# A change to a kernel

A Trainium2 kernel in raw Bass. Each change is traced through the code before it is run; then its result is given, and at the end why.

## The inputs

From the reference program:

~~~python
kernel_name = 'mk_cond_seq_d4_seqx_r8_4514a8'
~~~

The reference program's inputs, by name, type and shape:

~~~text
x: float32 [32, 128, 144]
cond_1152: float32 [32, 144]
L0_cond_w_mod: float32 [144, 864]
L0_cond_b_mod: float32 [864]
L0_cond_w_qkv: float32 [144, 432]
L0_cond_b_qkv: float32 [432]
L0_cond_g_q: float32 [9]
L0_cond_g_k: float32 [9]
L0_cond_w_proj: float32 [144, 144]
L0_cond_b_proj: float32 [144]
L0_cond_w1: float32 [144, 576]
L0_cond_b1: float32 [576]
L0_cond_w2: float32 [576, 144]
L0_cond_b2: float32 [144]
L1_cond_P: float32 [144, 64]
L1_cond_W: float32 [2016, 144]
L1_cond_b: float32 [2016]
L2_cond_W_qkv: float32 [144, 432]
L2_cond_b_qkv: float32 [432]
L2_cond_W_proj: float32 [144, 144]
L2_cond_b_proj: float32 [144]
L2_cond_W_fc1: float32 [144, 576]
L2_cond_b_fc1: float32 [576]
L2_cond_W_fc2: float32 [576, 144]
L2_cond_b_fc2: float32 [144]
L2_cond_W_ada: float32 [144, 864]
L2_cond_b_ada: float32 [864]
L3_cond_w_adaln: float32 [144, 864]
L3_cond_b_adaln: float32 [864]
L3_cond_w_qkv: float32 [144, 432]
L3_cond_b_qkv: float32 [432]
L3_cond_w_proj: float32 [144, 144]
L3_cond_b_proj: float32 [144]
L3_cond_w_gate: float32 [144, 4]
L3_cond_w1: float32 [4, 144, 576]
L3_cond_b1: float32 [4, 576]
L3_cond_w2: float32 [4, 576, 144]
L3_cond_b2: float32 [4, 144]
~~~

## The kernel

This version passes the check below. Parts that the changes do not touch are left out, as marked.

~~~python
from collections import deque
from contextlib import ExitStack
import numpy as np
# ... lines 4 to 9 stand in the diff
AX = mybir.AxisListType
B, T, C, NH, HD, FF, D = 32, 128, 144, 16, 9, 576, 64
G = 4
NG = B // G
NPAIR = B // 2
NW = 3
S_SQ = 14
SCALE = HD ** -0.5
EPS = 1e-6
SEM_SPAN = 4000
SH_A, SC_A, G_A, SH_M, SC_M, G_M = range(6)
class I:
    @staticmethod
    def memset(*a, **k):
        return lambda e: e.memset(*a, **k)
    @staticmethod
    def tensor_scalar(*a, **k):
        return lambda e: e.tensor_scalar(*a, **k)
    @staticmethod
    def activation(*a, **k):
        return lambda e: e.activation(*a, **k)
# ... lines 31 to 40 left out
    def transpose(*a, **k):
        return lambda e: e.transpose(*a, **k)
# ... lines 43 to 55 left out
    def tensor_tensor(*a, **k):
        return lambda e: e.tensor_tensor(*a, **k)
# ... lines 58 to 61 left out
    def matmul(*a, **k):
        return lambda e: e.matmul(*a, **k)
    @staticmethod
    def copy(*a, **k):
        return lambda e: e.copy(*a, **k)
# ... lines 67 to 70 left out
    def tensor_copy(*a, **k):
        return lambda e: e.tensor_copy(*a, **k)
# ... lines 73 to 125 left out
class Ring:
    def __init__(self, banks):
        self.banks, self.free, self.n = banks, [[] for _ in banks], 0
    def take(self):
        while True:
            for _ in self.banks:
                i = self.n % len(self.banks)
                self.n += 1
                if self.free[i] is not None:
                    w, self.free[i] = self.free[i], None
                    return i, self.banks[i], w
            yield
    def give(self, i, *ops):
        self.free[i] = list(flat(ops))
def program(nc, a, out):
    q = Queues()
    st = ExitStack()
    with st:
        def sb(name, shape, dt=F32):
            return st.enter_context(nc.sbuf_tensor("s_" + name, shape, dt))
        def pst(name, shape, dt=F32):
            return st.enter_context(nc.psum_tensor("p_" + name, shape, dt))
        sems = {}
        def sem(name):
            if name not in sems:
                sems[name] = st.enter_context(nc.semaphore("m_" + name))
            return sems[name]
        PE = lambda f, *w: q.put("tensor", f, *w)
        DV = lambda f, *w: q.put("vector", f, *w)
        AC = lambda f, *w: q.put("scalar", f, *w)
        PO = lambda f, *w: q.put("gpsimd", f, *w)
        DMA = lambda o, i, *w: q.put("sync", I.dma_start(o, i), *w, dma=True)
        LAY = (0, 2, 3)
        NE = {0: 1, 2: 1, 3: 4}
# ... lines 160 to 195 stand in the diff
        CQ = [sb(f"CQ{i}", [128, 32, HD]) for i in range(NW)]
        CS2 = sb("CS2", [128, 32, HD])
        s32 = [sb(f"s32{i}", [128, 4, 32]) for i in range(NW)]
        VA = [sb(f"VA{i}", [128, NH, 32]) for i in range(NW)]
        KT = [sb(f"KT{i}", [128, 8, 128], BF) for i in range(NW)]
        QT = [sb(f"QT{i}", [128, 8, 128], BF) for i in range(NW)]
        MX = [sb(f"MX{i}", [128, 2, NH]) for i in range(NW)]
        Pm = [sb(f"Pm{i}", [128, 1024]) for i in range(4)]
        RP = Ring(Pm)
        OT = [sb(f"OT{i}", [128, 512]) for i in range(NW)]
        ON = [sb(f"ON{i}", [128, C]) for i in range(NW)]
# ... lines 207 to 235 stand in the diff
        SB = [pst(f"S{i}", [128, 1024]) for i in range(2)]
        bank = [pst(f"B{i}", [128, 512]) for i in range(4)]
        RS = Ring(SB)
        RA = Ring(bank[0:2])
        RM = Ring(bank[2:4])
        vsc = nc.dram_tensor("vscratch", (B, 4096), F32, kind="Internal").ap()
        d_cond = [DMA(condT1[:], a["condT"][0:128]), DMA(condT2[:], a["condT"][128:145])]
        d_mod = {}
        d_eye = DMA(eye[:], a["eye"])
        for j, l in enumerate((0,)):
            w = WM[j]
            d_mod[l] = [DMA(w[0][:, 0:864], a[f"mod{l}"][0:128]), DMA(w[1][:, 0:864], a[f"mod{l}"][128:145])]
        d_x = []
        xr = a["x"].rearrange("(g b) t c -> g t b c", b=G)
        d_x.append(DMA(X[:, 0:G, :], xr[0]))
# ... lines 251 to 258 stand in the diff
        for g in range(1, NG):
# ... lines 260 to 268 stand in the diff
            m2 = PO(I.memset(KA[i][:], 0.0))
            m3 = PO(I.memset(VA[i][:], 0.0))
            cst.append([m1,
# ... lines 272 to 279 stand in the diff
        sil = []
        for cT, ex, sT, n, dd in ((condT1, ex1, sT1, 128, d_cond[0]), (condT2, ex2, sT2, 16, d_cond[1])):
            o = AC(I.activation(ex[0:n, :], cT[0:n, :], ACT.Exp, scale=-1.0), dd)
            o = DV(I.tensor_scalar(ex[0:n, :], ex[0:n, :], 1.0, None, ALU.add), o)
            o = DV(I.reciprocal(ex[0:n, :], ex[0:n, :]), o)
# ... lines 285 to 291 stand in the diff
                PE(I.matmul(bk[0:32, 0:432], sT1[:, :], w[0][:, 432 * hf:432 * hf + 432],
                                                    start=True, stop=False), fr, sil, dw)
                m = PE(I.matmul(bk[0:32, 0:432], sT2[:, :], w[1][:, 432 * hf:432 * hf + 432],
                                                        start=False, stop=True))
                c = AC(I.copy(mr[:, 432 * hf:432 * hf + 432], bk[0:32, 0:432]), m, rwait)
# ... lines 297 to 311 stand in the diff
            mod_t[l] = [s1, s2]
            yield
            last = []
            for k, kind in enumerate((G_A, G_M)):
                src = mr[:, C * kind:C * kind + C]
                dst = [MS[l][32 * j:32 * j + 32, C * k:C * k + C] for j in range(3)]
                h = DV(I.tensor_copy(dst[0], src), cp)
                r = DV(I.tensor_tensor(src, src, dst[0], ALU.subtract), h)
                m = DV(I.tensor_copy(dst[1], src), r)
                mm = DV(I.tensor_copy(JK[0:32, :], dst[1]), m, jk_free[0])
                r = DV(I.tensor_tensor(src, src, JK[0:32, :], ALU.subtract), mm)
                jk_free[0] = r
                last.append(DV(I.tensor_copy(dst[2], src), r))
            mod_s[l] = last
            yield
        jk_free = [None]
# ... lines 328 to 337 stand in the diff
            for i, b in enumerate(bs):
                o = DV(I.bn_stats(ST[p][:, i, :], X[:, b, :]), xw[b], st_free[p])
                st_ops.append(DV(I.bn_aggr(MV[p][:, i, :], ST[p][:, i, :]), o))
            o = DV(I.tensor_scalar(VE[p][:, 0, :], MV[p][:, :, 1], EPS, None, ALU.add), st_ops, ve_free[p])
            o = PO(I.tensor_tensor(VE[p][:, 1, :], VE[p][:, 0, :], half[:, 0:G], ALU.pow), o, d_half)
            yield
# ... lines 344 to 412 stand in the diff
                    m, abuf["VA"][p], c0[2])
            if l == 0:
                x3 = bk[:, 0:288].rearrange("p (h d) -> p h d", d=HD)
                s = s32[p]
                o = DV(I.tensor_reduce(s[:, 0, :], x3, AX.X, ALU.add), m, cv, abuf["s32"][p])
                o = DV(I.tensor_scalar(s[:, 1, :], s[:, 0, :], 1.0 / HD, None, ALU.mult), o)
                cc = DV(I.tensor_tensor(CQ[p][:, :, :], x3, s[:, 1, :].unsqueeze(2).to_broadcast([128, 32, HD]),
                                                  ALU.subtract), o, abuf["CQ"][p], cv)
                o = DV(I.tensor_tensor(CS2[:], CQ[p][:], CQ[p][:], ALU.mult), cc, cs2_free[0])
                o = DV(I.tensor_reduce(s[:, 0, :], CS2[:], AX.X, ALU.add), o)
# ... lines 423 to 432 left out
                src = CQ[p][:].rearrange("p (w h) d -> p w h d", w=2)
            else:
                src = bk[:, 0:288].rearrange("p (w h d) -> p w h d", w=2, d=HD)
# ... lines 436 to 442 left out
            rq = DV(I.tensor_tensor(R[:, 0], src[:, 0], qs[:, :, 0, :], ALU.subtract), hk, abuf["RQ"][p])
# ... lines 444 to 521 left out
            for h in range(NH):
                w, hh = h // 8, h % 8
                col = 512 * (h % 2) + 128 * (hh // 2)
                m = PE(I.matmul(
                    bo[32 * (h % 4):32 * (h % 4) + 32, 128 * (h // 4):128 * (h // 4) + 128],
                    VA[p][:, h, :], ph[w][1][:, col:col + 128], start=True, stop=True),
                    fro, ex[w], cv)
                if h == 7:
                    RP.give(ph[0][0], m)
                    yield
            RP.give(ph[1][0], m)
            abuf["VA"][p] = m
# ... lines 534 to 539 stand in the diff
            abuf["OT"][p] = m
            o3 = bd_[:, :].rearrange("p (h s) -> p h s", s=32)
            r = DV(I.reciprocal(RD[p][:, :], o3[:, :, HD]), m, abuf["ON"][p])
            n = DV(I.tensor_tensor(ON[p][:].rearrange("p (h d) -> p h d", d=HD), o3[:, :, 0:HD],
                                   RD[p][:].unsqueeze(2).to_broadcast([128, NH, HD]), ALU.mult), r)
            RA.give(kd, n)
            yield
            kt, bt, frt = yield from RA.take()
            PE(I.transpose(bt[:, 0:128], ON[p][:, 0:128], eye[:, :]), frt, n)
            m = PE(I.transpose(bt[0:16, 128:256], ON[p][:, 128:144], eye[:, :]))
            abuf["ON"][p] = m
            c1 = DV(I.tensor_copy(OF[p][0][:, :], bt[:, 0:128]), m, abuf["OF"][p])
            c2 = AC(I.copy(OF[p][1][0:16, :], bt[0:16, 128:256]), c1, abuf["OF"][p], ones_o[p])
            RA.give(kt, c1, c2)
            yield
            ky, by, fry = yield from RA.take()
# ... lines 556 to 563 stand in the diff
            xw[b], xr_[b] = xx, []
# ... lines 565 to 589 stand in the diff
                                                 ALU.subtract), mx)
                exq = AC(I.activation(R(3), R(2), ACT.Exp), d)
                r3 = lambda j: rt3[:, j, :].rearrange("p (b e f) -> p b e f", b=4, e=4)
                le = R2(0).unsqueeze(3).to_broadcast([128, 4, 4, 4])
                lf = R2(0).unsqueeze(2).to_broadcast([128, 4, 4, 4])
                g1 = DV(I.tensor_tensor(r3(0), lf, le, ALU.is_gt), o)
                g2 = DV(I.tensor_tensor(r3(1), lf, le, ALU.is_equal), o)
                g2 = DV(I.tensor_tensor(rt3[:, 1, :], rt3[:, 1, :], ltm[:], ALU.mult), g2, d_ltm)
                g2 = DV(I.tensor_tensor(rt3[:, 0, :], rt3[:, 0, :], rt3[:, 1, :], ALU.add), g1, g2)
                g2 = DV(I.tensor_reduce(R2(4), r3(0), AX.X, ALU.add), g2)
                g2 = DV(I.tensor_scalar(R(4), R(4), 1.5, None, ALU.is_lt), g2)
                g2 = DV(I.tensor_tensor(R(5), R(4), R(3), ALU.mult), g2, exq)
                s = DV(I.tensor_reduce(rt[:, 6, 0:4], R2(5), AX.X, ALU.add), g2)
                s = DV(I.reciprocal(rt[:, 7, 0:4], rt[:, 6, 0:4]), s)
                s = DV(I.tensor_tensor(R2(8), R2(5), rt[:, 7, 0:4].unsqueeze(2).to_broadcast([128, 4, 4]),
                                                 ALU.mult), s)
                cw = [s]
                yield
            acc = [None] * G
            for x in range(NE[l]):
                ev = []
# ... lines 611 to 621 stand in the diff
                            H[0:n, c, :], bk[0:n, :], ACT.Identity, bias=bias), m, h_free[0])
                    else:
                        o = DV(I.tensor_scalar(
                            H[0:n, c, :], bk[0:n, :], bias, None, ALU.add), m, h_free[0])
                    RM.give(k, o)
                    ev.append(o)
                    yield
                if x == NE[l] - 1:
                    xtm_free[0] = [m]
                a1 = AC(I.activation(H[:, 0:4, :], H[:, 0:4, :], ACT.Gelu_apprx_tanh), ev)
# ... lines 632 to 637 stand in the diff
                        for c in range(5):
                            n = 128 if c < 4 else 65
                            m = PE(I.matmul(
                                bk[:, 256 * i2:256 * i2 + C], H[0:n, c, 128 * i:128 * i + 128], w2[l][0:n, 5 * x + c, :],
                                start=(c == 0), stop=(c == 4)), fr, a2, ones_h)
                        if i2 == 0:
# ... lines 644 to 650 stand in the diff
                            i = 2 * hf + i2
# ... lines 652 to 661 stand in the diff
                        RM.give(k, os)
# ... lines 663 to 673 stand in the diff
                        xx = PO(I.tensor_tensor(X[:, bs, :], X[:, bs, :], TYM[:], ALU.add), y, ws)
                        tym_free[0] = xx
                        for b in range(bs.start, bs.stop):
# ... lines 677 to 685 stand in the diff
        rt_free = [None]
        outs = []
        u_ready = []
        def qr():
            w1 = list(d_qr)
            w2_ = [d_qr[1]]
            for k in range(D):
                n = C - k
                i, bk, fr = yield from RM.take()
                m = PE(I.matmul(bk[:, 0:n], eye[:, k:k + 1].to_broadcast([128, 128]),
# ... lines 696 to 715 left out
                w1 = [DV(I.scalar_tensor_tensor(T1[:, k:C], VS[:, 0:n], sc[:, 8:9], T1[:, k:C],
# ... lines 717 to 727 left out
            i, bk, fr = yield from RM.take()
# ... lines 729 to 738 left out
        cs_ready = []
        def rot():
            wr = []
            stg = [None, None]
            for n in range(8):
# ... lines 744 to 747 left out
                i, bk, fr = yield from RM.take()
# ... lines 749 to 764 left out
            for n in range(4):
                i, bk, fr = yield from RM.take()
# ... lines 767 to 790 left out
            for n in range(4):
                r = slice(4 * n, 4 * n + 4)
                i, bk, fr = yield from RM.take()
# ... lines 794 to 796 left out
                bv = bk[:, :].rearrange("p (a b) -> p a b", a=4)[:, :, 0:64]
# ... lines 798 to 803 left out
            for n in range(4):
# ... lines 805 to 809 left out
                i, bk, fr = yield from RM.take()
# ... lines 811 to 814 left out
                bv = bk[:, :].rearrange("p (a b) -> p a b", a=4)[:, :, 0:64]
# ... lines 816 to 824 left out
                i, bk, fr = yield from RM.take()
# ... lines 826 to 829 left out
                bv = bk[:, :].rearrange("p (a b) -> p a b", a=4)[:, :, 0:64]
# ... lines 831 to 835 left out
            for k in range(S_SQ):
                nxt = []
                for n in range(4):
                    r = slice(4 * n, 4 * n + 4)
                    i, bk, fr = yield from RM.take()
# ... lines 841 to 844 left out
                    bv = bk[:, :].rearrange("p (a b) -> p a b", a=4)
                    c = AC(I.mul(Cc[:, r, :], bv[:, :, 0:64], -2.0), m)
                    o = DV(I.tensor_tensor(HS[:, r, :], S[:, r, :], bv[:, :, 64:128],
                                                                 ALU.subtract), m, c)
                    RM.give(i, c, o)
                    s = DV(I.tensor_scalar(S[:, r, :], HS[:, r, :], 2.0, None, ALU.mult), o)
                    nxt.append([c, s] + (spread(n, HS, 2.0, o, m) if k < S_SQ - 1 else []))
                    yield
                fin = nxt
            o = []
            for n in range(4):
# ... lines 856 to 875 stand in the diff
            k, bk, fr = yield from RM.take()
            for i in (0, 2, 1, 3):
                b = G * g + i
                r = 64 * (b % 2)
                m = PE(I.matmul(
                    bk[r:r + 64, 128 * i:128 * i + 128], HS[r:r + 64, b // 2, :], ZT[r:r + 64, 128 * i:128 * i + 128],
                    start=True, stop=True), fr, z, cs_ready)
            zt_free[0] = m
            wv = []
# ... lines 885 to 889 left out
            for t in range(2):
                k, bk, fr = yield from RM.take()
                for i2 in range(2):
                    i = 2 * i2 + t
                    m = PE(I.matmul(bk[:, 256 * i2:256 * i2 + C],
                                              WZ[64 * t:64 * t + 64, 128 * i:128 * i + 128], UT[64 * t:64 * t + 64, :],
                                              start=True, stop=True), fr, wv)
                bs = range(G * g + t, G * g + G, 2)
                xv = X[:, G * g + t:G * g + G:2, :]
                yv = bk[:, :].rearrange("p (i c) -> p i c", i=2)[:, :, 0:C]
                o = DV(I.tensor_tensor(xv, xv, yv, ALU.add), m, [xr_[b] for b in bs])
                RM.give(k, o)
                for b in bs:
# ... lines 903 to 915 stand in the diff
            RP.give(i, q.q["tensor"][-1])
        h_free[0] = [mod_s[0], mod_s[3], ones_h]
        done = set()
        pj, aj, mj = deque(), deque(), deque()
        for l in LAY:
            for g in range(NG):
                need = {0: set(), 2: {("r", g)}, 3: {("m", 2, g)}}[l]
                prev = {("a", LAY[LAY.index(l) - (g < 2)], b) for b in range(G * ((g - 2) % NG), G * ((g - 2) % NG) + G)} \
                    if (l, g) > (0, 1) else set()
                gfree = {("m", LAY[LAY.index(l) - (g < 2)], (g - 2) % NG)} if (l, g) > (0, 1) else set()
# ... lines 926 to 935 left out
        def advance(kind, jobs, width, gap=0):
# ... lines 937 to 944 left out
            while len(act) < width and jobs and jobs[0][1] <= done and (not act or act[-1][2] >= gap):
                name, _, make = jobs.popleft()
# ... lines 947 to 967 left out
def layout(inputs):
# ... lines 969 to 971 left out
    a["condT"] = np.concatenate([g["cond_1152"].T, np.ones((1, B), f)], 0)
    def rows(w, b):
        return np.concatenate([w, b[None, :]], 0)
    names = {0: ("L0_cond_", "w_mod", "b_mod", "w_qkv", "b_qkv", "w_proj", "b_proj", "w1", "b1", "w2", "b2"),
             2: ("L2_cond_", "W_ada", "b_ada", "W_qkv", "b_qkv", "W_proj", "b_proj", "W_fc1", "b_fc1", "W_fc2", "b_fc2"),
             3: ("L3_cond_", "w_adaln", "b_adaln", "w_qkv", "b_qkv", "w_proj", "b_proj", "w1", "b1", "w2", "b2")}
    for l, (pre, *ns) in names.items():
        wm, bm, wq, bq, wp, bp, w1, b1, w2, b2 = (g[pre + n] for n in ns)
        a[f"mod{l}"] = rows(wm, bm)
        if l != 3:
# ... lines 982 to 991 stand in the diff
        ww[:, 4, 64] = b2
        bb = np.zeros((n, 5, 128), f)
        bb[:, 0:4] = b1[:, 0:512].reshape(n, 4, 128)
        bb[:, 4, 0:64] = b1[:, 512:576]
        a[f"pack{l}"] = np.concatenate([ww.reshape(n * 5, 128, C).transpose(1, 0, 2).reshape(128, -1),
                                        bb.reshape(n * 5, 128).T], 1)
    a["gqk"] = np.concatenate([np.tile(g["L0_cond_g_q"], NH), np.tile(g["L0_cond_g_k"], NH)])[None, :]
    qr1 = np.zeros((128, C), f)
    qr1[0:D] = g["L1_cond_P"].T
# ... lines 1001 to 1030 left out
~~~

## The check

Each version is built for the chip and then run in the instruction-level simulator with its race detector on. The run must end, and the outputs must be finite and agree with the reference within bounds. A version can fail by a data race, a semaphore race, a deadlock, NaN or inf, wrong values, a read of memory that it has not written, or a refusal by the build. The simulator fills memory that was never written with NaN and refuses most reads of bytes that still belong to an earlier tile. The race detector takes semaphore waits and drains, with what follows from them, as order. Queue order serves between TensorE's matmuls and transposes, except in the row-tile case below; on another engine it does not order a compute instruction's write after an earlier compute instruction's read, whatever the distance. It also counts as data races, when nothing orders them, two engines on one PSUM bank and 32-partition quadrant, reads included; two matmuls from different row tiles of one tiling mode into one bank and quadrant; and two Pool instructions in which different Q7 cores both read or both write the same 16 partitions, the cores being counted from each operand's start partition. A wait on an engine's compute instruction covers its earlier compute instructions. Most reads of SBUF or PSUM bytes last written under another tensor's name are refused, padding included.

## Change 1, to the kernel above

~~~diff
--- before.py
+++ after.py
@@ -4,6 +4,7 @@
 import concourse.bass as bass
 from concourse import mybir
 F32 = mybir.dt.float32
+F32R = mybir.dt.float32r
 BF = mybir.dt.bfloat16
 ALU = mybir.AluOpType
 ACT = mybir.ActivationFunctionType
@@ -160,36 +161,56 @@
         X = sb("X", [128, B, C])
         eye = sb("eye", [128, 128])
         eyeb = sb("eyeb", [128, 128], BF)
-        eye2 = sb("eye2", [128, 64])
         e3 = sb("e3", [96, 32], BF)
-        e3f = sb("e3f", [96, 32])
         ltm = sb("ltm", [128, 64])
         half = sb("half", [128, 32])
-        gqk = sb("gqk", [128, 32, HD])
-        wq1, wq2, wp, w11, w12, b1, w2, wg = {}, {}, {}, {}, {}, {}, {}, {}
-        mainA, mainB, packC = {}, {}, {}
+        WH, WL, WS, wp, packC, packP, w2, b1 = {}, {}, {}, {}, {}, {}, {}, {}
+        WCOLS = {l: 432 + NE[l] * FF + 80 for l in LAY}
+        PC = C + 4
         for l in LAY:
             n = NE[l]
-            wm = 432 + n * FF + C + (4 if l == 3 else 0)
             if l == 2:
-                mainA[l], mainB[l], packC[l] = mainA[0], mainB[0], packC[0]
+                packC[l], packP[l] = packC[0], packP[0]
             else:
-                mainA[l] = sb(f"mA{l}", [128, wm])
-                mainB[l] = sb(f"mB{l}", [32, wm])
-                packC[l] = sb(f"pC{l}", [128, n * 720 + n * 5])
-            wq1[l], wq2[l] = mainA[l][:, 0:432], mainB[l][0:17, 0:432]
-            w11[l] = mainA[l][:, 432:432 + n * FF]
-            w12[l] = mainB[l][0:16, 432:432 + n * FF]
-            wp[l] = mainA[l][:, 432 + n * FF:576 + n * FF], mainB[l][0:17, 432 + n * FF:576 + n * FF]
-            w2[l] = packC[l][:, 0:n * 720].rearrange("p (k c) -> p k c", c=C)
-            b1[l] = packC[l][:, n * 720:]
-        wg1, wg2 = mainA[3][:, 576 + 4 * FF:], mainB[3][0:16, 576 + 4 * FF:]
+                if l == 0:
+                    packC[l] = sb("pC0", [128, 725])
+                packP[l] = (sb(f"pP1{l}", [128, PC]), sb(f"pP2{l}", [17, PC]))
+            wp[l] = packP[l][0][:, 0:C], packP[l][1][:, 0:C]
+            if l != 3:
+                w2[l] = packC[l][:, 0:720].rearrange("p (k c) -> p k c", c=C)
+                b1[l] = packC[l][:, 720:]
+        wg1, wg2 = packP[3][0][:, C:PC], packP[3][1][0:16, C:PC]
+        with ExitStack() as early:
+            def eb(name, shape):
+                return early.enter_context(nc.sbuf_tensor("s_" + name, shape, F32))
+            SC = eb("SC", [128, NPAIR, 2, D])[:, :, :, :]
+            BD = eb("BD", [128, NPAIR, 128])[:, :, :]
+            BQ = eb("BQ", [128, 4, 128])[:, :, :]
+            ROT = [(eb(f"RW1{i}", [128, 512])[:, :], eb(f"RW2{i}", [17, 512])[:, :]) for i in range(2)]
+            VR = [eb(f"VR{i}", [32, 512])[:, :] for i in range(2)]
+            HS = eb("HS", [128, NPAIR, D])
+            MRS = [eb(f"MRS{i}", [32, 4, 80]) for i in range(2)]
+            condT1, condT2 = eb("cT1", [128, B]), eb("cT2", [17, B])
+            ex1, ex2 = eb("ex1", [128, B]), eb("ex2", [16, B])
+            sT1, sT2 = eb("sT1", [128, B]), eb("sT2", [17, B])
+            eye2, e3f, gqk = eb("eye2", [128, 64]), eb("e3f", [96, 32]), eb("gqk", [128, 32, HD])
+            U1, U2, UT = eb("U1", [128, 128]), eb("U2", [16, 128]), eb("UT", [128, C])
+            T1, T2 = eb("T1", [128, C]), eb("T2", [80, C])
+            VS, sc, JK = eb("VS", [128, C]), eb("scq", [128, 16]), eb("JK", [128, C])
+            ZT, WZ = eb("ZT", [128, 512]), eb("WZ", [128, 512])
+            Q2, Q3 = eb("Q2", [128, 4, D]), eb("Q3", [128, 4, D])
+        for l in (3, 0):
+            if l == 3:
+                packC[3] = sb("pC3", [128, 4 * 725])
+                w2[3] = packC[3][:, 0:2880].rearrange("p (k c) -> p k c", c=C)
+                b1[3] = packC[3][:, 2880:]
+            WH[l], WL[l] = sb(f"WH{l}", [128, WCOLS[l]], F32R), sb(f"WL{l}", [128, WCOLS[l]], F32R)
+            WS[l] = sb(f"WS{l}", [80, WCOLS[l]], F32R)
+        WH[2], WL[2], WS[2] = WH[0], WL[0], WS[0]
+        SG, SGS = sb("SG", [128, 2, 256]), sb("SGS", [80, 2, 256])
         MT1 = {l: sb(f"MT1{l}", [128, 4, B]) for l in LAY}
-        MT2 = {l: sb(f"MT2{l}", [16, 4, B]) for l in LAY}
+        MT2 = {l: sb(f"MT2{l}", [80, 4, B]) for l in LAY}
         MS = {l: sb(f"MS{l}", [96, 2 * C], BF) for l in LAY}
-        condT1, condT2 = sb("cT1", [128, B]), sb("cT2", [17, B])
-        ex1, ex2 = sb("ex1", [128, B]), sb("ex2", [16, B])
-        sT1, sT2 = sb("sT1", [128, B]), sb("sT2", [17, B])
         QA = [sb(f"QA{i}", [128, NH, 64], BF) for i in range(NW)]
         KA = [sb(f"KA{i}", [128, NH, 64], BF) for i in range(NW)]
         RQ = [sb(f"RQ{i}", [128, 2, NH, HD]) for i in range(NW)]
@@ -207,29 +228,20 @@
         RD = [sb(f"RD{i}", [128, NH]) for i in range(NW)]
         OF = [(sb(f"OF1{i}", [128, 128]), sb(f"OF2{i}", [17, 128])) for i in range(NW)]
         TY = [sb(f"TY{i}", [128, C]) for i in range(NW)]
-        Gt = [sb(f"Gt{i}", [128, G, 2 * C]) for i in range(2)]
-        XTA = [(sb(f"XA1{i}", [128, 512]), sb(f"XA2{i}", [17, 512])) for i in range(2)]
-        XTM = (sb("XM1", [128, 512]), sb("XM2", [17, 512]))
-        XH = [sb(f"XH{i}", [128, G, C]) for i in range(2)]
+        GA = [sb(f"GA{i}", [128, C]) for i in range(NW)]
+        GM = [sb(f"GM{i}", [128, 2, C]) for i in range(2)]
+        XTA = [tuple(sb(f"XA{n}{i}", [80 if n == "s" else 128, 512], F32R) for n in "hls") for i in range(2)]
+        XTM = tuple(sb(f"XM{n}", [80 if n == "s" else 128, 512], F32R) for n in "hls")
+        XF = [(sb(f"XF1{i}", [128, 512]), sb(f"XF2{i}", [80, 512])) for i in range(2)]
+        XH = [sb(f"XH{i}", [128, G, 208]) for i in range(2)]
         ST = [sb(f"ST{i}", [128, G, 6]) for i in range(2)]
         MV = [sb(f"MV{i}", [128, G, 2]) for i in range(2)]
         VE = [sb(f"VE{i}", [128, 2, G]) for i in range(2)]
         H = sb("H", [128, 5, 512])
         TYM = sb("TYM", [128, 2, C])
-        MA = sb("MA", [128, G, C])
+        MA = [CQ[n // 2][:].rearrange("p a b -> p (a b)")[:, C * (n % 2):C * (n % 2) + C] for n in range(4)]
         rt = sb("rt", [128, 12, 16])
         rt3 = sb("rt3", [128, 2, 64])
-        SC = packC[3][:, 0:2048].rearrange("p (a b c) -> p a b c", a=NPAIR, b=2)
-        BD = mainA[3][:, 0:2048].rearrange("p (a b) -> p a b", a=NPAIR)
-        BQ = sb("BQ", [128, 4, 128])[:, :, :]
-        ROT = [((packC, mainA)[i][3][:, 2048:2560], mainB[3][0:17, 512 * i:512 * i + 512]) for i in range(2)]
-        VR = [mainB[3][0:32, 1024 + 512 * i:1536 + 512 * i] for i in range(2)]
-        HS = sb("HS", [128, NPAIR, D])
-        U1, U2, UT = sb("U1", [128, 128]), sb("U2", [16, 128]), sb("UT", [128, C])
-        T1, T2 = sb("T1", [128, C]), sb("T2", [80, C])
-        VS, sc, JK = sb("VS", [128, C]), sb("scq", [128, 16]), sb("JK", [128, C])
-        ZT = sb("ZT", [128, 512])
-        WZ = sb("WZ", [128, 512])
         WM = [(Pm[2 * i][:, :], Pm[2 * i + 1][0:17, :]) for i in range(2)]
         MR = H[0:32, 0:2, :].rearrange("p a b -> p (a b)")[:, 0:864]
         MR2 = H[0:32, 2:4, :].rearrange("p a b -> p (a b)")[:, 0:864]
@@ -251,8 +263,7 @@
         d_eyeb = DV(I.tensor_copy(eyeb[:], eye[:]), d_eye)
         d_e3 = DV(I.tensor_copy(e3[:], e3f[:]), DMA(e3f[:], a["e3"]))
         d_half = DMA(half[:], a["half"])
-        d_w = {0: [DMA(mainA[0][:], a["main0"][0:128]), DMA(mainB[0][0:17, :], a["main0"][128:145]),
-                   DMA(packC[0][:], a["pack0"])]}
+        d_w = {}
         d_g = DMA(gqk[:], a["gqk"].rearrange("a (h d) -> a h d", d=HD).to_broadcast([128, 32, HD]))
         d_qr = [DMA(T1[:], a["qr1"]), DMA(T2[:], a["qr2"])]
         d_mod[2] = [DMA(WM[1][0][:, 0:864], a["mod2"][0:128]), DMA(WM[1][1][:, 0:864], a["mod2"][128:145])]
@@ -260,9 +271,22 @@
             d_x.append(DMA(X[:, G * g:G * g + G, :], xr[g]))
         d_eye2 = DMA(eye2[:], a["eye2"])
         d_ltm = DMA(ltm[:], a["ltm"])
+        sg_free = [None, None]
         def load_weights(l, *w):
-            d_w[l] = [DMA(mainA[l][:], a[f"main{l}"][0:128], w), DMA(mainB[l][0:17, :], a[f"main{l}"][128:145], w),
-                      DMA(packC[l][:], a[f"pack{l}"], w)]
+            ops = [DMA(packP[l][0][:], a[f"proj{l}"][0:128], w), DMA(packP[l][1][:], a[f"proj{l}"][128:145], w),
+                   DMA(packC[l][:], a[f"pack{l}"], w)]
+            for n, lo in enumerate(range(0, WCOLS[l], 256)):
+                k, r = n % 2, slice(lo, min(lo + 256, WCOLS[l]))
+                c = r.stop - lo
+                d1 = DMA(SG[:, k, 0:c], a[f"main{l}"][0:128, r], sg_free[k])
+                d2 = DMA(SGS[:, k, 0:c], a[f"mains{l}"][:, r], sg_free[k])
+                h1 = AC(I.copy(WH[l][:, r], SG[:, k, 0:c]), d1, w)
+                h2 = AC(I.copy(WS[l][:, r], SGS[:, k, 0:c]), d2, w)
+                l1 = DV(I.tensor_tensor(WL[l][:, r], SG[:, k, 0:c], WH[l][:, r].bitcast(F32), ALU.subtract), h1)
+                l2 = DV(I.tensor_tensor(WS[l][32:49, r], SGS[32:49, k, 0:c], WS[l][32:49, r].bitcast(F32), ALU.subtract), h2)
+                sg_free[k] = [h1, h2, l1, l2]
+                ops += [l1, l2, h2]
+            d_w[l] = ops
         cst = []
         for i in range(NW):
             m1 = PO(I.memset(QA[i][:], 0.0))
@@ -272,8 +296,11 @@
                         PO(I.memset(KA[i][:, :, 54:57], 1.0), m2),
                         PO(I.memset(VA[i][:, :, HD:HD + 1], 1.0), m3)])
         ones_o = [DV(I.memset(OF[i][1][:], 1.0)) for i in range(NW)]
-        ones_a = [DV(I.memset(XTA[i][1][:], 1.0)) for i in range(2)]
-        ones_m = DV(I.memset(XTM[1][:], 1.0))
+        z_xh = [PO(I.memset(XH[i][:], 0.0)) for i in range(2)]
+        z_mrs = []
+        for i in range(2):
+            o = DV(I.memset(MRS[i][:], 0.0))
+            z_mrs.append(DV(I.memset(MRS[i][:, 0:4:2, 16:49:32], 1.0), o))
         ones_h = None
         ones_s = DV(I.memset(sT2[:], 1.0))
         z_bd = PO(I.memset(BD, 0.0))
@@ -285,7 +312,7 @@
             sil.append(DV(I.tensor_tensor(sT[0:n, :], ex[0:n, :], cT[0:n, :], ALU.mult),
                           o, ones_s))
         mod_t, mod_s = {}, {}
-        def modulation(l, w, dw, mr, rwait):
+        def modulation(l, w, dw, mr, mrs, rwait):
             cp = []
             for hf in range(2):
                 i, bk, fr = yield from RM.take()
@@ -297,15 +324,19 @@
                 RM.give(i, c)
                 cp.append(c)
             yield
+            rs = []
+            for k, kind in enumerate((SH_A, SC_A, SH_M, SC_M)):
+                rs.append(DV(I.tensor_copy(mrs[:, k, :].rearrange("p (a c) -> p a c", c=16)[:, 0:5:2, :],
+                                           mr[:, C * kind + 128:C * kind + 144].unsqueeze(1).to_broadcast([32, 3, 16])),
+                             cp, z_mrs, rwait))
             i, bk, fr = yield from RM.take()
             for k, kind in enumerate((SH_A, SC_A, SH_M, SC_M)):
                 PE(I.transpose(bk[:, 64 * k:64 * k + 32], mr[:, C * kind:C * kind + 128],
                                                                 eye[0:32, 0:32]), fr, cp, d_eye)
-                t = PE(I.transpose(bk[0:16, 64 * k + 32:64 * k + 64],
-                                                                    mr[:, C * kind + 128:C * kind + 144], eye[0:32, 0:32]))
+                t = PE(I.transpose(bk[0:80, 64 * k + 32:64 * k + 64], mrs[:, k, :], eye[0:32, 0:32]), rs)
             bv = bk[:, 0:256].rearrange("p (k c) -> p k c", k=4)
             e1 = DV(I.tensor_copy(MT1[l][:, :, :], bv[:, :, 0:32]), t)
-            e2 = DV(I.tensor_copy(MT2[l][:, :, :], bv[0:16, :, 32:64]), t)
+            e2 = DV(I.tensor_copy(MT2[l][:, :, :], bv[0:80, :, 32:64]), t)
             s1 = DV(I.tensor_scalar(MT1[l][:, 1:4:2, :], MT1[l][:, 1:4:2, :], 1.0, None, ALU.add), e1)
             s2 = DV(I.tensor_scalar(MT2[l][:, 1:4:2, :], MT2[l][:, 1:4:2, :], 1.0, None, ALU.add), e2)
             RM.give(i, e1, e2)
@@ -328,10 +359,9 @@
         xw = [d_x[b // G] for b in range(B)]
         xr_ = [[] for _ in range(B)]
         xh_free = [None, None]
-        gt_ready, gt_free = {}, [None, None]
         xta_free, xta_ready = [[], []], {}
         xtm_free = [[]]
-        def norm_t(l, g, which, XT, xt_free, ring, keep, ones):
+        def norm_t(l, g, which, XT, xt_free, ring, keep):
             p = which
             bs = range(G * g, G * g + G)
             st_ops = []
@@ -344,69 +374,83 @@
             yield
             nz = []
             for i, b in enumerate(bs):
-                n = DV(I.tensor_scalar(XH[p][:, i, :], X[:, b, :], MV[p][:, i, 0:1],
-                                                           VE[p][:, 1, i:i + 1], ALU.subtract, ALU.mult), o, xh_free[p])
+                m_, r_ = MV[p][:, i, 0:1], VE[p][:, 1, i:i + 1]
+                n = DV(I.tensor_scalar(XH[p][:, i, 0:128], X[:, b, 0:128], m_, r_, ALU.subtract, ALU.mult), o, xh_free[p],
+                       z_xh[p])
+                n = DV(I.tensor_scalar(XH[p][:, i, 128:208].rearrange("p (a c) -> p a c", c=16)[:, 0:5:2, :],
+                                       X[:, b, 128:144].unsqueeze(1).to_broadcast([128, 3, 16]), m_, r_,
+                                       ALU.subtract, ALU.mult))
                 nz.append(n)
                 xr_[b] = [n]
             st_free[p] = ve_free[p] = nz[-1]
             yield
-            yield from turn(XH[p], nz, l, g, p, XT, xt_free, ring, keep, ones)
+            yield from turn(XH[p], nz, l, g, p, XT, xt_free, ring, keep)
         st_free, ve_free = [None, None], [None, None]
-        def turn(src, ready, l, g, p, XT, xt_free, ring, keep, ones):
+        def turn(src, ready, l, g, p, XT, xt_free, ring, keep):
             outs, tr = [], []
+            F1, F2 = XF[p]
             for i in range(G):
                 k, bk, fr = yield from ring.take()
                 PE(I.transpose(bk[:, 0:128], src[:, i, 0:128], eye[:, :]), fr, ready[i], d_eye)
-                t = PE(I.transpose(bk[0:16, 128:256], src[:, i, 128:144], eye[:, :]))
-                tr.append(t)
-                o1, o2 = XT[0][:, 128 * i:128 * i + 128], XT[1][0:16, 128 * i:128 * i + 128]
+                o1 = F1[:, 128 * i:128 * i + 128]
                 if l is None:
-                    c1 = DV(I.tensor_copy(o1, bk[:, 0:128]), t, xt_free)
-                    c2 = AC(I.copy(o2, bk[0:16, 128:256]), t, c1, xt_free, ones)
+                    t = PE(I.transpose(bk[0:16, 128:256], src[:, i, 128:144], eye[:, :]))
+                    c1 = DV(I.tensor_copy(o1, bk[:, 0:128]), t, xf_free[p])
+                    c2 = AC(I.copy(F2[0:16, 128 * i:128 * i + 128], bk[0:16, 128:256]), t, c1, xf_free[p])
                 else:
                     b = G * g + i
                     f = 2 * p
-                    c1 = DV(I.tensor_scalar(
-                        o1, bk[:, 0:128], MT1[l][:, f + 1, b:b + 1], MT1[l][:, f, b:b + 1], ALU.mult, ALU.add),
-                        t, xt_free, mod_t[l])
-                    c2 = AC(I.activation(
-                        o2, bk[0:16, 128:256], ACT.Identity, bias=MT2[l][:, f, b:b + 1],
-                        scale=MT2[l][:, f + 1, b:b + 1]), t, c1, xt_free, mod_t[l], ones)
+                    t = PE(I.transpose(bk[0:80, 128:256], src[:, i, 128:208], eye[:, :]))
+                    c1 = DV(I.tensor_scalar(o1, bk[:, 0:128], MT1[l][:, f + 1, b:b + 1], MT1[l][:, f, b:b + 1],
+                                            ALU.mult, ALU.add), t, xf_free[p], mod_t[l])
+                    c2 = AC(I.activation(F2[:, 128 * i:128 * i + 128], bk[0:80, 128:256], ACT.Identity,
+                                         bias=MT2[l][:, f, b:b + 1], scale=MT2[l][:, f + 1, b:b + 1]),
+                            t, c1, xf_free[p], mod_t[l])
+                tr.append(t)
                 ring.give(k, c1, c2)
                 outs += [c1, c2]
                 yield
             xh_free[p] = tr[-1]
+            if l is None:
+                keep.append(outs)
+                return
+            h1 = AC(I.copy(XT[0][:, :], F1[:, :]), outs, xt_free)
+            h2 = AC(I.copy(XT[2][:, :], F2[:, :]), outs, xt_free)
+            yield
+            l1 = DV(I.tensor_tensor(XT[1][:, :], F1[:, :], XT[0][:, :].bitcast(F32), ALU.subtract), h1, xt_free)
+            l2 = DV(I.tensor_tensor(XT[2][64:80, :], F2[64:80, :], XT[2][64:80, :].bitcast(F32), ALU.subtract), h2)
+            xf_free[p] = [l1, l2]
+            keep.append([l1, l2, h2])
             keep.append(outs)
-        def gates(l, g, i, ring):
-            b = G * g + i
-            k, bk, fr = yield from ring.take()
-            m = PE(I.matmul(bk[:, 0:288], e3[:, b:b + 1].to_broadcast([96, 128]), MS[l][:, :],
-                                                  start=True, stop=True), fr, mod_s[l], d_e3)
-            c = AC(I.copy(Gt[g % 2][:, i, :], bk[:, 0:288]), m, gt_free[g % 2])
-            ring.give(k, c)
+        xf_free = [None, None]
+        def mm_split(o, X_, W_, m, n, swap, *w):
+            for j, (x_, w_) in enumerate(((0, 0), (1, 0), (0, 1), (2, 2))):
+                x, y = X_[x_][:, m], W_[w_][:, n]
+                r = PE(I.matmul(o, x if swap else y, y if swap else x, start=(j == 0), stop=(j == 3)), w)
+            return r
+        def gates(l, bs, k, dst, ring, free):
+            kb, bk, fr = yield from ring.take()
+            for n, b in enumerate(bs):
+                m = PE(I.matmul(bk[:, 256 * n:256 * n + C], e3[:, b:b + 1].to_broadcast([96, 128]),
+                                MS[l][:, C * k:C * k + C], start=True, stop=True), fr, mod_s[l], d_e3)
+            c = AC(I.copy(dst, bk[:, :].rearrange("p (n c) -> p n c", n=2)[:, 0:len(bs), 0:C]), m, free)
+            ring.give(kb, c)
             return c
+        gm_free = [None, None]
         def prep_att(l, g):
             p = g % 2
             keep = []
-            yield from norm_t(l, g, 0, XTA[p], xta_free[p], RA, keep, ones_a[p])
-            gts = []
-            for i in range(G):
-                gts.append((yield from gates(l, g, i, RA)))
-                if i % 2:
-                    yield
-            gt_ready[l, g] = gts
+            yield from norm_t(l, g, 0, XTA[p], xta_free[p], RA, keep)
             xta_ready[l, g] = keep[0]
             xta_free[p] = []
-        abuf = {n: [None] * NW for n in ("QA", "KA", "RQ", "CQ", "VA", "KT", "QT", "OT", "ON", "OF", "TY", "MX", "s32")}
+        abuf = {n: [None] * NW for n in ("QA", "KA", "RQ", "CQ", "VA", "KT", "QT", "OT", "ON", "OF", "TY", "MX", "s32", "GA")}
         cs2_free = [None]
         def att(l, b):
             g, i, p = b // G, b % G, (b + B * LAY.index(l)) % NW
-            xt1, xt2 = XTA[g % 2]
             c0 = cst[p]
             kb, bk, fr = yield from RA.take()
-            PE(I.matmul(bk[:, 0:432], xt1[:, 128 * i:128 * i + 128], wq1[l], start=True, stop=False),
-               fr, xta_ready[l, g], d_w[l])
-            m = PE(I.matmul(bk[:, 0:432], xt2[:, 128 * i:128 * i + 128], wq2[l], start=False, stop=True))
+            m = mm_split(bk[:, 0:432], XTA[g % 2], (WH[l], WL[l], WS[l]), slice(128 * i, 128 * i + 128),
+                         slice(0, 432), True, fr, xta_ready[l, g], d_w[l])
             xta_free[g % 2].append(m)
             yield
             cv = AC(I.copy(VA[p][:, :, 0:HD], bk[:, 288:432].rearrange("p (h d) -> p h d", d=HD)),
@@ -534,6 +578,7 @@
             oc = AC(I.copy(OT[p][:], bo[:, :]), m, abuf["OT"][p])
             RA.give(ko, oc)
             yield
+            ga = yield from gates(l, [b], 0, GA[p][:, :].unsqueeze(1), RA, abuf["GA"][p])
             kd, bd_, frd = yield from RA.take()
             for j in range(4):
                 m = PE(I.transpose(bd_[:, 128 * j:128 * j + 128], OT[p][:, 128 * j:128 * j + 128], eye[:, :]), frd, oc)
@@ -556,8 +601,8 @@
             PE(I.matmul(by[:, 0:C], OF[p][0][:, :], wp[l][0], start=True, stop=False), fry, c1, c2)
             m = PE(I.matmul(by[:, 0:C], OF[p][1][:, :], wp[l][1], start=False, stop=True))
             abuf["OF"][p] = m
-            y = DV(I.tensor_tensor(TY[p][:], by[:, 0:C], Gt[g % 2][:, i, 0:C], ALU.mult),
-                   m, gt_ready[l, g], abuf["TY"][p])
+            y = DV(I.tensor_tensor(TY[p][:], by[:, 0:C], GA[p][:, :], ALU.mult), m, ga, abuf["TY"][p])
+            abuf["GA"][p] = y
             RA.give(ky, y)
             xx = PO(I.tensor_tensor(X[:, b, :], X[:, b, :], TY[p][:], ALU.add), y, xw[b], xr_[b])
             abuf["TY"][p] = xx
@@ -565,25 +610,26 @@
             yield
         h_free = [[mod_done] for mod_done in (None, None)]
         hbufs = 1
-        tym_free, ma_free = [None], [None]
+        tym_free, ma_free = [None], [None, None]
         def mlp(l, g):
             keep = []
             p = g % 2
-            yield from norm_t(l, g, 1, XTM, xtm_free[0], RM, keep, ones_m)
+            yield from norm_t(l, g, 1, XTM, xtm_free[0], RM, keep)
             ready = keep[0]
             users = []
             cw = []
             if l == 3:
                 k, bk, fr = yield from RM.take()
                 for i in range(G):
-                    PE(I.matmul(bk[:, 4 * i:4 * i + 4], XTM[0][:, 128 * i:128 * i + 128], wg1,
-                                                      start=True, stop=False), fr, ready, d_w[3])
-                    m = PE(I.matmul(bk[:, 4 * i:4 * i + 4], XTM[1][0:16, 128 * i:128 * i + 128],
+                    PE(I.matmul(bk[:, 4 * i:4 * i + 4], XF[1][0][:, 128 * i:128 * i + 128], wg1,
+                                                      start=True, stop=False), fr, keep[1], d_w[3])
+                    m = PE(I.matmul(bk[:, 4 * i:4 * i + 4], XF[1][1][0:16, 128 * i:128 * i + 128],
                                                           wg2, start=False, stop=True))
                 R = lambda j: rt[:, j, :]
                 R2 = lambda j: rt[:, j, :].rearrange("p (b e) -> p b e", e=4)
                 o = DV(I.tensor_copy(R(0), bk[:, 0:16]), m, rt_free[0])
                 RM.give(k, o)
+                xf_free[1].append(m)
                 yield
                 mx = DV(I.tensor_reduce(rt[:, 1, 0:4], R2(0), AX.X, ALU.max), o)
                 d = DV(I.tensor_tensor(R2(2), R2(0), rt[:, 1, 0:4].unsqueeze(2).to_broadcast([128, 4, 4]),
@@ -611,11 +657,9 @@
                 for c in range(5):
                     n = 128 if c < 4 else 64
                     k, bk, fr = yield from RM.take()
-                    lo = FF * x + 128 * c
-                    PE(I.matmul(bk[0:n, :], w11[l][:, lo:lo + n], XTM[0][:, :],
-                                                             start=True, stop=False), fr, ready, d_w[l])
-                    m = PE(I.matmul(bk[0:n, :], w12[l][:, lo:lo + n], XTM[1][0:16, :],
-                                                                 start=False, stop=True))
+                    lo = 432 + FF * x + 128 * c
+                    m = mm_split(bk[:, :], XTM, (WH[l], WL[l], WS[l]), slice(0, 512), slice(lo, lo + 128), False,
+                                 fr, ready, d_w[l])
                     bias = b1[l][0:n, 5 * x + c:5 * x + c + 1]
                     if c % 2:
                         o = AC(I.activation(
@@ -632,6 +676,8 @@
                 a2 = AC(I.activation(H[0:64, 4, :], H[0:64, 4, :], ACT.Gelu_apprx_tanh), ev)
                 yield
                 for hf in range(2):
+                    if x == NE[l] - 1:
+                        gm = yield from gates(l, range(G * g + 2 * hf, G * g + 2 * hf + 2), 1, GM[hf][:], RM, gm_free[hf])
                     k, bk, fr = yield from RM.take()
                     for i2 in range(2):
                         i = 2 * hf + i2
@@ -644,7 +690,7 @@
                             yield
                     bs = slice(G * g + 2 * hf, G * g + 2 * hf + 2)
                     yv = bk[:, :].rearrange("p (i c) -> p i c", i=2)[:, :, 0:C]
-                    gv = Gt[p][:, 2 * hf:2 * hf + 2, C:2 * C]
+                    gv = GM[hf][:]
                     if l == 3:
                         os = []
                         for i2 in range(2):
@@ -652,10 +698,10 @@
                             s = rt[:, 8, 4 * i + x:4 * i + x + 1]
                             if x == 0:
                                 o = DV(I.tensor_scalar(
-                                    MA[:, i, :], bk[:, 256 * i2:256 * i2 + C], s, None, ALU.mult), m, cw, ma_free[0])
+                                    MA[i], bk[:, 256 * i2:256 * i2 + C], s, None, ALU.mult), m, cw, ma_free[hf], abuf['CQ'])
                             else:
                                 o = DV(I.scalar_tensor_tensor(
-                                    MA[:, i, :], bk[:, 256 * i2:256 * i2 + C], s, MA[:, i, :], ALU.mult, ALU.add),
+                                    MA[i], bk[:, 256 * i2:256 * i2 + C], s, MA[i], ALU.mult, ALU.add),
                                     m, cw, acc[i])
                             acc[i] = o
                             os.append(o)
@@ -663,11 +709,13 @@
                         if x == NE[l] - 1:
                             rt_free[0] = os
                             y = DV(I.tensor_tensor(
-                                TYM[:], MA[:, 2 * hf:2 * hf + 2, :], gv, ALU.mult), os, tym_free[0])
-                            ma_free[0] = y
+                                TYM[:], CQ[hf][:].rearrange("p a b -> p (a b)").rearrange("p (n c) -> p n c", n=2), gv, ALU.mult), os, gm, tym_free[0])
+                            gm_free[hf] = y
+                            ma_free[hf] = y
                     else:
                         y = DV(I.tensor_tensor(TYM[:], yv, gv, ALU.mult),
-                               m, tym_free[0])
+                               m, gm, tym_free[0])
+                        gm_free[hf] = y
                         RM.give(k, y)
                     if x == NE[l] - 1:
                         ws = [xw[b] for b in range(bs.start, bs.stop)] + [xr_[b] for b in range(bs.start, bs.stop)]
@@ -677,9 +725,8 @@
                             xw[b], xr_[b] = xx, []
                     yield
                 h_free[0] = [m]
-            gt_free[p] = y
             if l == 0 and g == NG - 1:
-                load_weights(2, m)
+                load_weights(2, m, xtm_free[0])
             if l == 3:
                 outs.append(DMA(out[G * g:G * g + G].rearrange("b t c -> t b c"), X[:, G * g:G * g + G, :],
                                 [xw[b] for b in range(G * g, G * g + G)]))
@@ -856,20 +903,18 @@
                 r = slice(4 * n, 4 * n + 4)
                 o.append(DV(I.tensor_tensor(HS[:, r, :], S[:, r, :], Cc[:, r, :], ALU.add), fin[n]))
             cs_ready.extend(o)
-            load_weights(3, o, m)
-            yield
-        Q2, Q3 = sb("Q2", [128, 4, D]), sb("Q3", [128, 4, D])
+            yield
         z_bq = PO(I.memset(BQ, 0.0))
         bq_free, q2_free, q3_free = [None], [None], [None]
         zt_free, wz_free = [None], [None]
         def rotate(g):
             keep = []
-            yield from turn(X[:, G * g:G * g + G, :], [xw[b] for b in range(G * g, G * g + G)], None, g, 1, XTM,
-                            xtm_free[0], RM, keep, ones_m)
+            yield from turn(X[:, G * g:G * g + G, :], [xw[b] for b in range(G * g, G * g + G)], None, g, 1, None,
+                            None, RM, keep)
             k, bk, fr = yield from RM.take()
-            PE(I.matmul(bk[:, :], U1[:, :], XTM[0][:, :], start=True, stop=False), fr, keep[0], u_ready)
-            m = PE(I.matmul(bk[:, :], U2[:, :], XTM[1][0:16, :], start=False, stop=True))
-            xtm_free[0] = [m]
+            PE(I.matmul(bk[:, :], U1[:, :], XF[1][0][:, :], start=True, stop=False), fr, keep[0], u_ready)
+            m = PE(I.matmul(bk[:, :], U2[:, :], XF[1][1][0:16, :], start=False, stop=True))
+            xf_free[1] = [m]
             z = AC(I.copy(ZT[:, :], bk[:, :]), m, zt_free[0])
             RM.give(k, z)
             yield
@@ -903,13 +948,16 @@
                     xw[b], xr_[b] = o, []
                 yield
             wz_free[0] = m
-        for _ in modulation(0, WM[0], d_mod[0], MR, None):
+            if g == NG - 1:
+                load_weights(3, m, z, wv)
+        load_weights(0)
+        for _ in modulation(0, WM[0], d_mod[0], MR, MRS[0], None):
             pass
-        for _ in modulation(2, WM[1], d_mod[2], MR2, None):
+        for _ in modulation(2, WM[1], d_mod[2], MR2, MRS[1], None):
             pass
         m2q = q.q["tensor"][-1]
         d_mod[3] = [DMA(WM[1][0][:, 0:864], a["mod3"][0:128], m2q), DMA(WM[1][1][:, 0:864], a["mod3"][128:145], m2q)]
-        for _ in modulation(3, WM[1], d_mod[3], MR2, mod_s[2]):
+        for _ in modulation(3, WM[1], d_mod[3], MR2, MRS[1], mod_s[2] + mod_t[2]):
             pass
         ones_h = DV(I.memset(H[64:128, 4, :], 1.0))
         for i in range(4):
@@ -982,10 +1030,14 @@
             w1, b1, w2, b2 = w1[None], b1[None], w2[None], b2[None]
         n = len(w1)
         z = np.zeros((1, n * FF), f)
-        parts = [rows(wq, bq), np.concatenate([w1.transpose(1, 0, 2).reshape(C, n * FF), z], 0), rows(wp, bp)]
-        if l == 3:
-            parts.append(np.concatenate([g["L3_cond_w_gate"], np.zeros((1, 4), f)], 0))
-        a[f"main{l}"] = np.concatenate(parts, 1)
+        m = np.concatenate([rows(wq, bq), np.concatenate([w1.transpose(1, 0, 2).reshape(C, n * FF), z], 0),
+                            np.zeros((C + 1, 80), f)], 1)
+        ms = np.zeros((80, m.shape[1]), f)
+        ms[0:17] = ms[32:49] = m[128:145]
+        ms[64:80] = m[128:144]
+        a[f"main{l}"], a[f"mains{l}"] = m[0:128], ms
+        gate = np.concatenate([g["L3_cond_w_gate"], np.zeros((1, 4), f)], 0) if l == 3 else np.zeros((C + 1, 4), f)
+        a[f"proj{l}"] = np.concatenate([rows(wp, bp), gate], 1)
         ww = np.zeros((n, 5, 128, C), f)
         ww[:, 0:4] = w2[:, 0:512].reshape(n, 4, 128, C)
         ww[:, 4, 0:64] = w2[:, 512:576]
~~~

### Trace

1. Hunks in order.
   - Imports add `F32R`.
   - Allocation: combined weights become `WH/WL/WS` (float32r), `packP` and `packC`. Scratch moves into `with ExitStack() as early`, and `pC3, WH3, WL3, WS3, WH0, WL0, WS0` are allocated after it closes. `SG/SGS` are added and `MT2` grows to 80 rows.
   - Buffers: `Gt` becomes `GA/GM`, `XTA/XTM` become triples, `XF` is added, `XH` is 208 wide and `MA` views `CQ`.
   - `load_weights` stages 256 columns at a time and splits them high and low.
   - Memsets are added for `XH` and `MRS`; `modulation` transposes an 80-column `mrs`.
   - `norm_t/turn/mm_split/gates/att` follow the three-part layout.
   - `mlp`: gate router on `XF[1]`, `mm_split`, `GM`, and `load_weights(2, m, xtm_free[0])`.
   - `rotate` uses `XF[1]`, and `load_weights(3, m, z, wv)` moves to its last group. `load_weights(0)` is issued first.
   - `layout` gives `main`, `mains` and `proj`.

2. Do the 80-row operands carry the right sum? `ms` rows 0:17 and 32:49 hold W rows 128:145, and rows 64:80 hold rows 128:144. After the split, `WS` is high in 0:17, low in 32:49, high in 64:80. `XF2` holds x in blocks 0, 32 and 64, and `XT[2][64:80]` is replaced by the low part. The four products are Xh·Wh, Xl·Wh, Xh·Wl and the small-row sum. This closes.

3. Is the bias row 1? `MRS[:, 0:4:2, 16:49:32] = 1.0` sets columns 16 and 48 of the shift entries. The scale entries hold 0 there, and `s2` makes them 1. `XH` columns 144 and 176 are zero from `z_xh`. Activation gives 0·1+1 = 1 in rows 16 and 48. Rows 17:32 and 49:64 give 0. All were written first.

4. Expert chunk c = 4 reads `lo:lo+128`. For x = 3, lo = 432+1728+512 = 2672, end 2800, below 2816. For layer 0, lo = 944, end 1072, below 1088. In bounds; the 80 padding columns are loaded too.

5. Does SBUF fit? Bytes per partition:
   - X 18432, eye 512, eyeb 256, e3 64, ltm 256, half 128, pC0 2900, four `packP` 2368: 24916.
   - pC3 11600, layer 3 weights 3·11264 = 33792, layer 0 weights 3·4352 = 13056: 83364.
   - SG, SGS 4096; MT1, MT2 3072; MS 1728: 92260.
   - QA, KA 12288; RQ 3456; CQ 3456; CS2 1152; s32 1536; VA 6144; KT, QT 12288; MX 384: 132964.
   - Pm 16384; OT 6144; ON 1728; RD 192; OF 3072; TY 1728; GA 1728; GM 2304: 166244.
   - XTA 12288; XTM 6144; XF 8192; XH 6656; ST, MV, VE 320; H 10240; TYM 1152; rt 768; rt3 512; halfp 4: 212520.
   The Trainium skill's SBUF page gives about 208 KiB usable, 212992. It fits by about 300 bytes, and rounding to 32 adds about 92.

6. Which late tensors share bytes with the early ones? Early sizes:
   - SC 8192, BD 8192, BQ 2048, ROT 8192, VR 4096, HS 4096: 34816.
   - MRS 2560, cond/ex/sT 768: 38144.
   - eye2 256, e3f 128, gqk 1152: 39680.
   - U1 512, U2 512, UT 576, T1 576, T2 576: 42432.
   - VS 576, scq 64, JK 576: 43648.
   - ZT 2048 (43648 to 45696), WZ 2048 (to 47744), Q2 1024, Q3 1024 (to 49792).
   Fewer-partition tensors still reserve their bytes on all partitions. The late region begins at the same base: pC3 11600 plus 33792 ends at 45392, 45408 with rounding. `WH0` therefore runs from 45392 to 49744.
   It overlies the last 304 bytes of ZT, all of WZ, all of Q2 and nearly all of Q3; `WL0` meets Q3's last 48 bytes. The order `for l in (3, 0)` puts layer 3 lowest, but layer 3 is about 4400 bytes shorter than the early set.

7. Is `WH0` live while ZT and WZ are written? `load_weights(0)` fills it before any job. `WH[2] = WH[0]`, refilled by `load_weights(2, m, xtm_free[0])`, called inside `mlp(0, 7)`. `rotate(7)` works on the X that `mlp(0, 7)` finishes, so its write `z = AC(I.copy(ZT[:, :], bk[:, :]), m, zt_free[0])` is issued after that call. WZ is an operand of the later matmuls `WZ[64 * t:64 * t + 64, ...]`, so its writes (left out) also fall there. Layer 2 then reads `WH[2][:, 0:432]` in `att`; ZT's tail covers columns 0 to 75 and WZ the next 512.

8. Could the exact place of the rotate jobs rescue it? Those lines are left out. If the rotates interleave with layer 0, `att(0, b)` of later groups reads clobbered `WH0`. If they all follow layer 0, the layer 2 load is clobbered. Layer 2 needs `("r", g)`, so group 7 cannot avoid it. No wait in `load_weights(2, ...)` names `z`, `wv` or a rotate matmul. Only `load_weights(3, m, z, wv)` does, and it fills other bytes.

9. Race or refused read? `z` waits a TensorE matmul, which covers earlier `WH0` reads, and later rotate matmuls wait `z` and `wv`, so many later TensorE reads are ordered after the clobber. Those reads meet bytes last written under `s_ZT` or `s_WZ`, which is refused. Unordered pairs are also possible: a TensorE weight read issued between `z` and the next TensorE wait. Those depend on the schedule.

10. Remaining places. `MA` on `CQ[0]`, `CQ[1]`: layer 3 skips the `l == 0` branch, and the x = 0 write waits `abuf['CQ']`. `GM` is freed by `y`, and `GA` by `abuf["GA"]`. `SG` reuse waits h1, h2, l1, l2. `xf_free[1].append(m)` follows a list set in `turn`. These close.

11. Ranking: the layout overlap of `WH0` with ZT, WZ, Q2 and Q3 comes first. TensorE reading weight bytes last written by rotate's scratch follows on every order of jobs, and a data race on the same bytes is possible beside it. The forecast is a refused read of another tensor's data.

Verdict before the run: it reads memory that it has not written, or goes out of bounds (chance of passing: 17 in 100).

### Result

The version read memory that it had not written, or went out of bounds.

~~~text
RuntimeError: Attempt to read data for sbuf tensor s_WL0 (id: 55) accessed memory that's potentially conflicting with
  - s_Q3 (line 185, 
~~~

## Trying a fix

Step 6 already found this: `s_WL0` begins at 49744 and `s_Q3` ends at 49792, the pair in the cut message, while `WH0` covers `ZT`, `WZ` and `Q2`. The repair tried here is to lower rotation scratch and raise layer 0's weights until only setup buffers share their bytes.

~~~diff
--- before.py
+++ after.py
@@ -190,8 +190,4 @@
             VR = [eb(f"VR{i}", [32, 512])[:, :] for i in range(2)]
             HS = eb("HS", [128, NPAIR, D])
-            MRS = [eb(f"MRS{i}", [32, 4, 80]) for i in range(2)]
-            condT1, condT2 = eb("cT1", [128, B]), eb("cT2", [17, B])
-            ex1, ex2 = eb("ex1", [128, B]), eb("ex2", [16, B])
-            sT1, sT2 = eb("sT1", [128, B]), eb("sT2", [17, B])
             eye2, e3f, gqk = eb("eye2", [128, 64]), eb("e3f", [96, 32]), eb("gqk", [128, 32, HD])
             U1, U2, UT = eb("U1", [128, 128]), eb("U2", [16, 128]), eb("UT", [128, C])
@@ -200,4 +196,8 @@
             ZT, WZ = eb("ZT", [128, 512]), eb("WZ", [128, 512])
             Q2, Q3 = eb("Q2", [128, 4, D]), eb("Q3", [128, 4, D])
+            condT1, condT2 = eb("cT1", [128, B]), eb("cT2", [17, B])
+            ex1, ex2 = eb("ex1", [128, B]), eb("ex2", [16, B])
+            sT1, sT2 = eb("sT1", [128, B]), eb("sT2", [17, B])
+            MRS = [eb(f"MRS{i}", [32, 4, 80]) for i in range(2)]
         for l in (3, 0):
             if l == 3:
@@ -205,4 +205,6 @@
                 w2[3] = packC[3][:, 0:2880].rearrange("p (k c) -> p k c", c=C)
                 b1[3] = packC[3][:, 2880:]
+                rt = sb("rt", [128, 12, 16])
+                rt3 = sb("rt3", [128, 2, 64])
             WH[l], WL[l] = sb(f"WH{l}", [128, WCOLS[l]], F32R), sb(f"WL{l}", [128, WCOLS[l]], F32R)
             WS[l] = sb(f"WS{l}", [80, WCOLS[l]], F32R)
@@ -241,6 +243,4 @@
         TYM = sb("TYM", [128, 2, C])
         MA = [CQ[n // 2][:].rearrange("p a b -> p (a b)")[:, C * (n % 2):C * (n % 2) + C] for n in range(4)]
-        rt = sb("rt", [128, 12, 16])
-        rt3 = sb("rt3", [128, 2, 64])
         WM = [(Pm[2 * i][:, :], Pm[2 * i + 1][0:17, :]) for i in range(2)]
         MR = H[0:32, 0:2, :].rearrange("p a b -> p (a b)")[:, 0:864]
@@ -951,5 +951,4 @@
             if g == NG - 1:
                 load_weights(3, m, z, wv)
-        load_weights(0)
         for _ in modulation(0, WM[0], d_mod[0], MR, MRS[0], None):
             pass
@@ -960,4 +959,5 @@
         for _ in modulation(3, WM[1], d_mod[3], MR2, MRS[1], mod_s[2] + mod_t[2]):
             pass
+        load_weights(0, mod_t[3])
         ones_h = DV(I.memset(H[64:128, 4, :], 1.0))
         for i in range(4):
~~~

Moving 3328 setup bytes last ends the rotation scratch at 46464. The 1280 bytes of `rt` and `rt3` push `WH0` to 46688, 224 above it, with no growth in total. `load_weights(0, mod_t[3])` waits the last `MRS` transposes, which follow the modulations' uses of the condition buffers. `rt` is first written behind `d_w[3]`. The main risks are a hidden fault in the new layout's other reuse and rotation reads in left-out lines that `m, z, wv` may not cover. Chance of passing: 62 in 100.

The patched version read memory that it had not written, or went out of bounds.

~~~text
RuntimeError: Attempt to read data for sbuf tensor s_sT1 (id: 46) accessed memory that's potentially conflicting with
  - s_WH0 (line 146, 
~~~

### A second try, on top of the first

The run no longer names `s_Q3`, but the first patch fell short: it laid setup buffers under `WH0`. By count `s_sT1` lies at 46976 to 47104 inside `s_WH0` from 46688 to 51040, the pair in the cut message. The printed waits put `load_weights(0, mod_t[3])` after the modulation transposes, so how the reuse fails is not visible; it likely rests on left-out queue code. A repair can keep every early tensor below `WH0`, whose fill comes first. `MRS` can be a view of `H`, as `MR` is, which drops 2560 and ends the early set at 47232. `packP[3]`, loaded only with layer 3, can follow `rt3`, raising `WH0` to at least 47856. The shared `MRS` then gets a wait on `mod_t[0]` before modulation 2 rewrites it. `load_weights(0)` goes back to its first place.

~~~diff
--- before.py
+++ after.py
@@ -175,10 +175,9 @@
                 if l == 0:
                     packC[l] = sb("pC0", [128, 725])
-                packP[l] = (sb(f"pP1{l}", [128, PC]), sb(f"pP2{l}", [17, PC]))
-            wp[l] = packP[l][0][:, 0:C], packP[l][1][:, 0:C]
+                    packP[l] = (sb(f"pP1{l}", [128, PC]), sb(f"pP2{l}", [17, PC]))
             if l != 3:
+                wp[l] = packP[l][0][:, 0:C], packP[l][1][:, 0:C]
                 w2[l] = packC[l][:, 0:720].rearrange("p (k c) -> p k c", c=C)
                 b1[l] = packC[l][:, 720:]
-        wg1, wg2 = packP[3][0][:, C:PC], packP[3][1][0:16, C:PC]
         with ExitStack() as early:
             def eb(name, shape):
@@ -199,5 +198,4 @@
             ex1, ex2 = eb("ex1", [128, B]), eb("ex2", [16, B])
             sT1, sT2 = eb("sT1", [128, B]), eb("sT2", [17, B])
-            MRS = [eb(f"MRS{i}", [32, 4, 80]) for i in range(2)]
         for l in (3, 0):
             if l == 3:
@@ -207,4 +205,7 @@
                 rt = sb("rt", [128, 12, 16])
                 rt3 = sb("rt3", [128, 2, 64])
+                packP[3] = (sb("pP13", [128, PC]), sb("pP23", [17, PC]))
+                wp[3] = packP[3][0][:, 0:C], packP[3][1][:, 0:C]
+                wg1, wg2 = packP[3][0][:, C:PC], packP[3][1][0:16, C:PC]
             WH[l], WL[l] = sb(f"WH{l}", [128, WCOLS[l]], F32R), sb(f"WL{l}", [128, WCOLS[l]], F32R)
             WS[l] = sb(f"WS{l}", [80, WCOLS[l]], F32R)
@@ -245,4 +246,5 @@
         WM = [(Pm[2 * i][:, :], Pm[2 * i + 1][0:17, :]) for i in range(2)]
         MR = H[0:32, 0:2, :].rearrange("p a b -> p (a b)")[:, 0:864]
+        MRS = H[0:32, 4, 0:320].rearrange("p (k c) -> p k c", k=4)
         MR2 = H[0:32, 2:4, :].rearrange("p a b -> p (a b)")[:, 0:864]
         SB = [pst(f"S{i}", [128, 1024]) for i in range(2)]
@@ -299,7 +301,6 @@
         z_xh = [PO(I.memset(XH[i][:], 0.0)) for i in range(2)]
         z_mrs = []
-        for i in range(2):
-            o = DV(I.memset(MRS[i][:], 0.0))
-            z_mrs.append(DV(I.memset(MRS[i][:, 0:4:2, 16:49:32], 1.0), o))
+        o = DV(I.memset(MRS, 0.0))
+        z_mrs.append(DV(I.memset(MRS[:, 0:4:2, 16:49:32], 1.0), o))
         ones_h = None
         ones_s = DV(I.memset(sT2[:], 1.0))
@@ -951,13 +952,13 @@
             if g == NG - 1:
                 load_weights(3, m, z, wv)
-        for _ in modulation(0, WM[0], d_mod[0], MR, MRS[0], None):
+        load_weights(0)
+        for _ in modulation(0, WM[0], d_mod[0], MR, MRS, None):
             pass
-        for _ in modulation(2, WM[1], d_mod[2], MR2, MRS[1], None):
+        for _ in modulation(2, WM[1], d_mod[2], MR2, MRS, mod_t[0]):
             pass
         m2q = q.q["tensor"][-1]
         d_mod[3] = [DMA(WM[1][0][:, 0:864], a["mod3"][0:128], m2q), DMA(WM[1][1][:, 0:864], a["mod3"][128:145], m2q)]
-        for _ in modulation(3, WM[1], d_mod[3], MR2, MRS[1], mod_s[2] + mod_t[2]):
+        for _ in modulation(3, WM[1], d_mod[3], MR2, MRS, mod_s[2] + mod_t[2]):
             pass
-        load_weights(0, mod_t[3])
         ones_h = DV(I.memset(H[64:128, 4, :], 1.0))
         for i in range(4):
~~~

The early set ends 624 bytes below `WH0`, so layer 0 and layer 2 weights share no bytes with it. `H` is taken by the first `mlp` behind `mod_s[3]`, which follows, on the same DVE queue, the copies that waited the last `MRS` transposes. Moving tensors adds no space. What remains shared sits under layer 3, filled after `m, z, wv`. A left-out late reader, or a fault in the split layout that was never reached, is the main risk. Chance of passing: 60 in 100.

The patched version passed the check.

The run bears out that `WH0` above all the early scratch suffices. Why the first patch's order failed stays unexplained; the left-out queue code was a guess. Corrections: "`s_WL0` begins at 49744" should be 49760 with rounding, and "`WH0` covers `ZT`" holds for its last 288 bytes. With rounding, the second try puts `WH0` at 47904, so the early set ends 672 bytes below it, not 624. The patch cures the overlap, unrun on a chip. It gives up the second `MRS` buffer, so modulation 2 now waits `mod_t[0]`.

## Why change 1 failed

Bytes shared under two names are safe only when every read finds its own tensor's write last, and each tensor's writes are ordered after the other's last use. The first half follows from the check's rule on last writers, the second from its race detector. Here `WH0` and `WL0` were filled first, the scratch was written over them, and the weights were read without a refill in between. Before the change the rotation scratch `ZT`, `WZ`, `Q2` and `Q3` had allocations of their own, and `load_weights(3, o, m)` filled the shared layer 3 buffers late.

A chip would be harmed (not run). `ZT`'s tail lies on `WH0` columns that layer 2's qkv reads, and for the last group its ScalarE copy is queued behind `load_weights(2, ...)`.

The trace in hindsight. Step 6 decided it.

False in numbers: step 6, "runs from 45392 to 49744" (45408 to 49760), "`WL0` meets Q3's last 48 bytes" and "last 304 bytes of ZT". With its own rounded 45408, the overlaps are 32 bytes (49760 to 49792) and 288 bytes. Step 7, "columns 0 to 75", follows from that; the value is 0 to 71.

Step 9 names `ZT` and `WZ` as the tensors whose bytes the refused reads meet. The message names `Q3`, whose writes are left out. Step 8 covers both places that the unseen rotate jobs could take, and nothing in the results contradicts it.

The runs settle that both layouts found space. The first patch's failure shows that a margin above the rotation scratch alone was not enough. Step 9's possible race on the same bytes cannot arise in the patched version, where `WH0` and `WL0` share no bytes with the early set.

To carry over. When scratch is freed early and its bytes are reused, add up both layouts in allocation order. For every later tensor below the early scratch's end, check that the fill which its reads rely on is ordered after the scratch's last use, or that the tensor is dead, and refilled before it is read again, wherever the scratch is in use.
